# Gated cross-attention and a two-layer windowed-attention transformer over sixteen batches

A Trainium2 kernel in raw Bass, and a series of changes to it. Each change is traced through the code, then its result is given.

The kernel issues explicit instruction streams for the five engines, and four of them (tensor, scalar, vector, GpSimd) walk the same software pipeline of steps from `FIRST` to `LAST`, each working in a step on batches at fixed offsets. A cross-attention stage handles the 16 batches in pairs, then 32 batch-layer items run through attention, and the feed-forward part runs once per group of four. The eight PSUM banks have fixed names (`QB`, `KB`, `VB`, `TQ`, `TK`, `SA`, `SB`, `OB`) and are shared by the three stages, while many SBUF tiles exist twice and are chosen by `m.j`. All order between engines, and much of the order within one, comes from counting semaphores that are raised on completion and awaited with `wait_ge` or `passed`.

## The inputs

The reference program's inputs, by name, type and shape:

~~~text
x: float32 [16, 128, 128]
ctx_768: float32 [16, 120, 96]
g_xattn: float32 [1]
g_ffn: float32 [1]
L0_xattn_ln1_g: float32 [128]
L0_xattn_ln1_b: float32 [128]
L0_xattn_ln2_g: float32 [96]
L0_xattn_ln2_b: float32 [96]
L0_xattn_Wq: float32 [128, 128]
L0_xattn_bq: float32 [128]
L0_xattn_Wk: float32 [96, 128]
L0_xattn_bk: float32 [128]
L0_xattn_Wv: float32 [96, 128]
L0_xattn_bv: float32 [128]
L0_xattn_Wo: float32 [128, 128]
L0_xattn_bo: float32 [128]
L0_ffn_wqkv: float32 [2, 128, 1536]
L0_ffn_q_scale: float32 [2, 64]
L0_ffn_k_scale: float32 [2, 64]
L0_ffn_wo: float32 [2, 512, 128]
L0_ffn_ln_g: float32 [2, 128]
L0_ffn_ln_b: float32 [2, 128]
L0_ffn_w1: float32 [2, 128, 682]
L0_ffn_b1: float32 [2, 682]
L0_ffn_w2: float32 [2, 341, 128]
L0_ffn_b2: float32 [2, 128]
~~~

## The kernel

This version passes the check below. Parts that the changes do not touch are left out, as marked.

~~~python
from contextlib import ExitStack
import numpy as np
import concourse.bass as bass
from concourse import mybir
F32 = mybir.dt.float32
F32R = mybir.dt.float32r
ALU = mybir.AluOpType
ACT = mybir.ActivationFunctionType
AX = mybir.AxisListType
B, N, D = 16, 128, 128
NC, DC = 120, 96
HEADS, DH, W = 8, 64, 64
INNER = HEADS * DH
PAIRS = HEADS // 2
DEPTH = 2
HID = int(D * 4 * 2 / 3)
CH = [(0, 128), (128, 128), (256, HID - 256)]
GB = 4
NG = B // GB
XB = 2
NX = B // XB
ALL = DEPTH * B
KC = DC + 1
EPS = 1e-5
FAR = 1e30
LN_SCALE = 2.0 ** 16
LN_BACK = 8.0 * float(np.log(2.0))
# ... lines 28 to 46 left out
def build(nc, x, ctx_768, g_xattn, g_ffn, ln1_g, ln1_b, ln2_g, ln2_b, Wq, bq, Wk, bk, Wv, bv, Wo, bo,
          wqkv, q_scale, k_scale, wo, ln_g, ln_b, w1, b1, w2, b2, rot, mask, ident, out):
    ctx = ExitStack()
    with ctx:
        def sb(name, shape, dt=F32):
            return ctx.enter_context(nc.sbuf_tensor(name, shape, dt))
        def sem(name):
            return ctx.enter_context(nc.semaphore(name))
        def sem2(name):
            return [sem(name + "0"), sem(name + "1")]
        def sb2(name, shape, dt=F32):
            return [sb(name + "0", shape, dt), sb(name + "1", shape, dt)]
# ... lines 59 to 81 left out
        w1_raw = sb("w1_raw", [D, DEPTH, 2 * HID])
        w1g = sb("w1g", [D, DEPTH, 2 * HID])
        w2_raw = sb("w2_raw", [128, DEPTH, 3, D])
        lgb = sb("lgb", [128, 3, DEPTH])
        b1_raw = sb("b1_raw", [128, DEPTH, 6])
        b1_all = sb("b1_all", [128, DEPTH, 6])
        qks = sb("qks", [128, DEPTH, 2, DH])
        ctab = sb("ctab", [128, DEPTH, 2, DH])
        stab = sb("stab", [128, DEPTH, 2, DH])
        xt = sb("xt", [N, B, D])
        ct = sb("ct", [NC, B, DC])
        xs = sb("xs", [D, B, N + 1])
        hn = sb("hn", [D, B, N])
        zx = hn
        h_hi, h_lo = sb("h_hi", [D, B, N], F32R), sb("h_lo", [D, B, N], F32R)
        bst = sb("bst", [128, NX, 2 * XB, 6])
        mv, lnv, r1 = sb("mv", [128, NX, 2 * XB, 2]), sb("lnv", [128, NX, 2 * XB]), sb("r1", [128, NX, 2 * XB])
        x1T, c1T = sb("x1T", [D, XB * N]), sb("c1T", [KC, XB, NC])
        xtT, xv = sb("xtT", [KC, XB, N]), sb("xv", [NC, XB, D])
        xp, xpT = sb("xp", [N, XB, NC]), sb("xpT", [NC, XB, N])
        nmx, nmb, xsum, xri = (sb(n, [128, XB]) for n in ("nmx", "nmb", "xsum", "xri"))
        bst2, mv2 = sb("bst2", [128, XB, 6]), sb("mv2", [128, XB, 2])
        lnv2, r2 = sb("lnv2", [128, XB]), sb("r2", [128, XB])
        zo = sb("zo", [N, XB, D])
        sqr = sb2("sqr", [N, 2 * INNER])
        ss, ssc, lns, rr = (sb2(n, [N, 2 * HEADS]) for n in ("ss", "ssc", "lns", "rr"))
        cs, sn = sb2("cs", [N, 2 * INNER]), sb2("sn", [N, 2 * INNER])
        qT, kT = sb2("qT", [128, PAIRS, N]), sb2("kT", [128, PAIRS, N])
        vv = sb2("vv", [N, INNER])
        pp = sb2("pp", [128, 2, PAIRS, 128])
        nm, psum_, pri = (sb2(n, [128, HEADS]) for n in ("nm", "psum_", "pri"))
# ... lines 113 to 118 left out
        ps = ctx.enter_context(nc.psum_tensor("ps", [128, 8, 512], F32))
        QB, KB, VB, TQ, TK, SA, SB, OB = range(8)
        Y, DEV, VAR = slice(0, N), slice(N, 2 * N), slice(2 * N, 3 * N)
# ... lines 122 to 127 left out
        cst_v, cen_ok, tanh_done, tab_done = (sem(n) for n in ("cst_v", "cen_ok", "tanh_done", "tab_done"))
        wT_ps, wT_done, fold_ps, fold_done = (sem(n) for n in ("wT_ps", "wT_done", "fold_ps", "fold_done"))
        whi_done, wlo_done, layer_w1, b1_ps, b1_done = (sem(n) for n in ("whi_done", "wlo_done", "layer_w1", "b1_ps", "b1_done"))
        x_st, x_rs, x_z, x_zc, x_zT, x_cT, x_1T, x_c1T = (
            sem(n) for n in ("x_st", "x_rs", "x_z", "x_zc", "x_zT", "x_cT", "x_1T", "x_c1T"))
        x_t_ps, x_t, x_v_ps, x_v, x_s, x_nm, x_p, x_ri = (
            sem(n) for n in ("x_t_ps", "x_t", "x_v_ps", "x_v", "x_s", "x_nm", "x_p", "x_ri"))
        x_pT_ps, x_pT, x_y_ps, x_res, x_st2, x_rs2, x_z2, x_T2, x_out = (
            sem(n) for n in ("x_pT_ps", "x_pT", "x_y_ps", "x_res", "x_st2", "x_rs2", "x_z2", "x_T2", "x_out"))
# ... lines 137 to 140 left out
        tq_done, tk_done, aq_done, ak_done, mk_done = (sem(n) for n in ("tq_done", "tk_done", "aq_done", "ak_done", "mk_done"))
        qT_ps, kT_ps, qT_ready, kT_ready, v_ready = (sem(n) for n in ("qT_ps", "kT_ps", "qT_ready", "kT_ready", "v_ready"))
        s_ps = sem("s_ps")
        nm_done, p_done, ri_ready, pn_ready, pt_ps, pt_ready = (
            sem2(n) for n in ("nm_done", "p_done", "ri_ready", "pn_ready", "pt_ps", "pt_ready"))
        o_ps, oT_ready, y_ps, x_upd = (sem(n) for n in ("o_ps", "oT_ready", "y_ps", "x_upd"))
        m_ps, d2_ready, var_ps, lnl_done, rstd_ready, hn_ready = (
            sem(n) for n in ("m_ps", "d2_ready", "var_ps", "lnl_done", "rstd_ready", "hn_ready"))
        ha_ps, hg_ps, gl_ready, u_ready = (
            [sem(f"{n}{c}") for c in range(3)] for n in ("ha_ps", "hg_ps", "gl_ready", "u_ready"))
        f_acc, f_upd, fh_hi, fh_lo, f_T, f_out, stored = (
            sem(n) for n in ("f_acc", "f_upd", "fh_hi", "fh_lo", "f_T", "f_out", "stored"))
        class Batch:
            def __init__(self, i):
                self.i = i
                self.j = i % 2
                self.layer = i // B
                self.b = i % B
        class Step:
            def __init__(self, n):
                self.n = n
            def at(self, d):
                return Batch(self.n + d)
            def on(self, d):
                return 0 <= self.n + d < ALL
            def pair(self, d):
                i = self.n + d
                return i // XB if 0 <= i < B and i % XB == XB - 1 else None
            def group(self, d):
                i = self.n + d
                return i // GB if 0 <= i < ALL and i % GB == GB - 1 else None
        FIRST, LAST = -16, ALL + 4
        def pipeline(step, before={}):
            for n in range(FIRST, LAST + 1):
                before.get(n, lambda: None)()
                step(Step(n))
        def passed(eng, s, value):
            if value > 0:
                eng.wait_ge(s, value)
        def apart(s, value, k):
            nc.vector.wait_ge(s, value)
            nc.vector.memset(mark_v[:, k:k + 1], 0.0)
        def h_of(b):
            return xs[:, bass.ds(b, 1), 0:N].rearrange("p o n -> p (o n)")
        def halves(t, b, nb):
            return t[0:64, bass.ds(b, nb), 0:N], t[64:128, bass.ds(b, nb), 1:N + 1]
        def wcols(layer, part):
            return slice((layer * 3 + part) * INNER, (layer * 3 + part + 1) * INNER)
        XCH = ((0, 2), (2, 4), (4, 8), (8, 16))
        CCH = ((0, 2), (2, 8), (8, 16))
        @block.sync
        def _(sp):
            def rows(t, src, ch):
                return t[:, ch[0]:ch[1], :], src[ch[0]:ch[1]].rearrange("b n d -> n b d")
            sp.dma_start(*rows(xt, x, XCH[0])).then_inc(ld_x[0], 16)
            sp.dma_start(idn[:], ident).then_inc(ld_id, 16)
            sp.dma_start(wq_s[:], Wq).then_inc(ld_xw, 16)
            sp.dma_start(wo_s[:], Wo).then_inc(ld_xw, 16)
            sp.dma_start(*rows(xt, x, XCH[1])).then_inc(ld_x[1], 16)
            sp.dma_start(*rows(xt, x, XCH[2])).then_inc(ld_x[2], 16)
            sp.dma_start(*rows(ct, ctx_768, CCH[1])).then_inc(ld_c[1], 16)
            sp.dma_start(wqkv_raw[:, 0, :], wqkv[0]).then_inc(ld_w[0], 16)
            sp.dma_start(*rows(xt, x, XCH[3])).then_inc(ld_x[3], 16)
            sp.dma_start(*rows(ct, ctx_768, CCH[2])).then_inc(ld_c[2], 16)
            sp.dma_start(w1_raw[:], w1.rearrange("l d n -> d l n")).then_inc(ld_ffn, 16)
            for k, v in enumerate((ln_g, ln_b, b2)):
# ... lines 207 to 217 left out
            for g in range(NG):
                sp.wait_ge(f_out, g + 1)
                sp.dma_start(out[g * GB:(g + 1) * GB].rearrange("b n d -> n b d"), xt[:, g * GB:(g + 1) * GB, :]).then_inc(stored, 16)
            sp.wait_ge(stored, 16 * NG)
        @block.gpsimd
        def _(pool):
            pool.dma_start(ct[:, 0:2, :], ctx_768[0:2].rearrange("b n d -> n b d")).then_inc(ld_c[0], 16)
            pool.dma_start(rott[:], rot).then_inc(ld_small, 16)
            pool.dma_start(qks[:, :, 0, :], q_scale.partition_broadcast(128)).then_inc(ld_small, 16)
            pool.dma_start(qks[:, :, 1, :], k_scale.partition_broadcast(128)).then_inc(ld_small, 16)
            pool.dma_start(msk[:], mask).then_inc(ld_small, 16)
            T = nc.gpsimd.tensor_tensor
# ... lines 230 to 235 left out
            def weights_low(layer, k):
                part = (1, 0, 2)[k]
                pool.wait_ge(whi_done, layer * 3 + k + 1)
                T(wqkv_lo[:, wcols(layer, part)], raw_flat[:, wcols(layer, part)], wqkv_hi[:, wcols(layer, part)].bitcast(F32),
                  ALU.subtract).then_inc(wlo_done, 1)
# ... lines 241 to 246 left out
            def token_low(p):
                pool.wait_ge(xh_hi, p + 1)
                at = slice(p * XB, p * XB + XB)
                T(h_lo[:, at, :], xs[:, at, 0:N], h_hi[:, at, :].bitcast(F32), ALU.subtract).then_inc(xh_lo, 1)
            def group_low(g):
                pool.wait_ge(fh_hi, g + 1)
                at = slice(g * GB, g * GB + GB)
                T(h_lo[:, at, :], xs[:, at, 0:N], h_hi[:, at, :].bitcast(F32), ALU.subtract).then_inc(fh_lo, 1)
            def normalise(m, a):
                pool.wait_ge(ri_ready[a], m.i + 1)
                T(pp[m.j][:, a, :, :], pp[m.j][:, a, :, :],
                  pri[m.j][:, a * 4:a * 4 + 4].unsqueeze(2).to_broadcast([128, PAIRS, 128]), ALU.mult).then_inc(pn_ready[a], 1)
            def rotate(m, s):
                part = slice(s * INNER, (s + 1) * INNER)
                pool.wait_ge((tq_done, tk_done)[s], m.i + 1)
                T(cs[m.j][:, part], cs[m.j][:, part], sn[m.j][:, part], ALU.add).then_inc((aq_done, ak_done)[s], 1)
            def unit_k(m):
                k = cs[m.j][:, INNER:2 * INNER].rearrange("p (h d) -> p h d", d=DH)
                pool.wait_ge(ak_done, m.i + 1)
                pool.wait_ge(r_ready, m.i + 1)
                T(k, k, rr[m.j][:, HEADS:2 * HEADS].unsqueeze(2).to_broadcast([128, HEADS, DH]), ALU.mult).then_inc(mk_done, 1)
            def clamped(m):
                pool.wait_ge(redq_done, m.i + 1)
                pool.wait_ge(redk_done, m.i + 1)
                nc.gpsimd.tensor_scalar(ssc[m.j][:], ss[m.j][:], 1e-24, None, ALU.max).then_inc(ss_ready, 1)
            def step(s):
# ... lines 273 to 280 left out
                if s.on(1):
                    normalise(s.at(1), 0)
                if s.group(-5) is not None and s.group(-5) < NG:
                    group_low(s.group(-5))
                if s.pair(6) is not None:
# ... lines 286 to 294 left out
        def _(pe):
            mm, tr = nc.tensor.matmul, nc.tensor.transpose
            def pairs_by(i):
                return min(max((i + 1) // XB, 0), NX)
            def groups_by(i):
                return min(max((i + 1) // GB, 0), 2 * NG)
            def weights_turned():
                pe.wait_ge(ld_id, 16)
# ... lines 303 to 324 left out
            def qkv(m, part):
                whi, wlo = wqkv_hi[:, wcols(m.layer, part)], wqkv_lo[:, wcols(m.layer, part)]
                hi, lo = h_hi[:, m.b, :], h_lo[:, m.b, :]
                mm(ps[:, part, :], hi, whi, start=True, stop=False)
                mm(ps[:, part, :], hi, wlo, start=False, stop=False)
                mm(ps[:, part, :], lo, whi, start=False, stop=True).then_inc((q_ps, k_ps, v_ps)[part], 1)
            def project_k(m):
                if m.b == 0:
                    pe.wait_ge(wlo_done, 3 * m.layer + 1)
                if m.layer == 0 and m.b % XB == 0:
                    pe.wait_ge(xh_lo, m.b // XB + 1)
                if m.layer == 1 and m.b % GB == 0:
                    pe.wait_ge(fh_lo, m.b // GB + 1)
                passed(pe, tk_done, m.i)
                if m.i <= B:
                    passed(pe, x_res, XB * pairs_by(m.i + 3))
                qkv(m, 1)
            def project_q(m):
                if m.b == 0:
                    pe.wait_ge(wlo_done, 3 * m.layer + 2)
                passed(pe, tq_done, m.i)
                if m.i <= B:
                    passed(pe, x_1T, pairs_by(m.i + 5))
                passed(pe, f_upd, 2 * groups_by(m.i - 6))
                qkv(m, 0)
            def project_v(m):
                if m.b == 0:
                    pe.wait_ge(wlo_done, 3 * m.layer + 3)
                passed(pe, v_ready, m.i)
                if m.i <= B:
                    passed(pe, x_t, pairs_by(m.i + 7))
                passed(pe, u_ready[2], groups_by(m.i - 3))
                qkv(m, 2)
            def tokens_T(p):
                n = p * XB + XB - 1 - 9
                pe.wait_ge(x_z, XB * p + XB)
                passed(pe, tq_done, n + 4)
                passed(pe, x_1T, p)
                passed(pe, f_upd, 2 * groups_by(n - 2))
                for i in range(XB):
                    last = tr(ps[:, QB, i * 128:i * 128 + 128], zx[:, p * XB + i, :], idn[:])
                last.then_inc(x_zT, 1)
            def context_T(p):
                n = p * XB + XB - 1 - 8
                pe.wait_ge(x_zc, XB * p + XB)
                passed(pe, nm_done[1], n + 2)
                passed(pe, x_pT, p)
                for i in range(XB):
                    last = tr(ps[0:DC, SB, i * NC:(i + 1) * NC], ct[:, p * XB + i, :], idn[0:NC, 0:NC])
                last.then_inc(x_cT, 1)
            def query_in(p):
                n = p * XB + XB - 1 - 8
                if p == 0:
                    pe.wait_ge(fold_done, 3)
                pe.wait_ge(x_1T, p + 1)
                passed(pe, v_ready, n + 1)
                passed(pe, x_t, p)
                passed(pe, gl_ready[1], groups_by(n - 2))
                mm(ps[0:KC, VB, 0:XB * N], mq[:], x1T[:], start=True, stop=True).then_inc(x_t_ps, 1)
            def context_scores(p):
                n = p * XB + XB - 1 - 8
                pe.wait_ge(x_t, p + 1)
                pe.wait_ge(x_c1T, p + 1)
                passed(pe, u_ready[1], groups_by(n - 2))
                for i in range(XB):
                    last = mm(ps[:, SB, i * NC:(i + 1) * NC], xtT[:, i, :], c1T[:, i, :], start=True, stop=True)
                last.then_inc(x_s, 1)
            def values_in(p):
                n = p * XB + XB - 1 - 8
                passed(pe, kT_ready, n + 3)
                passed(pe, x_out, 2 * p)
                passed(pe, u_ready[0], groups_by(n - 2))
                for i in range(XB):
                    last = mm(ps[0:NC, TK, i * D:(i + 1) * D], c1T[:, i, :], wvo[:], start=True, stop=True)
                last.then_inc(x_v_ps, 1)
            def probs_T(p):
                pe.wait_ge(x_p, XB * p + XB)
                for i in range(XB):
                    last = tr(ps[0:NC, SB, i * N:(i + 1) * N], xp[:, i, :], idn[:])
                last.then_inc(x_pT_ps, 1)
            def mix(p):
# ... lines 406 to 411 left out
                last.then_inc(x_y_ps, 1)
            def out_T(p):
                n = p * XB + XB - 1 - 8
                pe.wait_ge(x_z2, XB * p + XB)
                passed(pe, pt_ready[1], n + 2)
                passed(pe, x_v, p + 1)
                for i in range(XB):
                    last = tr(ps[:, TK, i * N:(i + 1) * N], zo[:, i, :], idn[:])
                last.then_inc(x_T2, 1)
            def rows_q(m):
                pe.wait_ge(aq_done, m.i + 1)
                passed(pe, pt_ready[0], m.i - 1)
                passed(pe, gl_ready[0], groups_by(m.i - 4))
                for c in range(PAIRS):
                    last = tr(ps[:, TQ, c * 128:(c + 1) * 128], cs[m.j][:, c * 128:(c + 1) * 128], idn[:])
                last.then_inc(qT_ps, 1)
            def rows_k(m):
                pe.wait_ge(mk_done, m.i + 1)
                passed(pe, pt_ready[1], m.i - 1)
                if m.i < B:
                    passed(pe, x_out, 2 * pairs_by(m.i + 5))
                passed(pe, u_ready[0], groups_by(m.i - 4))
                for c in range(PAIRS):
                    last = tr(ps[:, TK, c * 128:(c + 1) * 128], cs[m.j][:, INNER + c * 128:INNER + (c + 1) * 128], idn[:])
                last.then_inc(kT_ps, 1)
            def scores_(m):
                pe.wait_ge(qT_ready, m.i + 1)
                pe.wait_ge(kT_ready, m.i + 1)
                passed(pe, nm_done[0], m.i)
                passed(pe, nm_done[1], m.i)
                if m.i < B:
                    passed(pe, x_pT, pairs_by(m.i + 6))
                passed(pe, u_ready[1], groups_by(m.i - 4))
                passed(pe, f_out, groups_by(m.i - 7) - NG)
                for c in range(PAIRS):
                    for a in range(2):
                        r = slice(a * 64, a * 64 + 64)
                        last = mm(ps[:, SA + a, c * 128:(c + 1) * 128], qT[m.j][r, c, :], kT[m.j][r, c, :], start=True, stop=True)
                last.then_inc(s_ps, 1)
            def weights_T(m, a):
                pe.wait_ge(pn_ready[a], m.i + 1)
                passed(pe, (qT_ready, kT_ready)[a], min(m.i + 2, ALL))
                if a == 1 and m.i < B:
                    passed(pe, x_v, pairs_by(m.i + 7))
                for c in range(PAIRS):
                    last = tr(ps[:, TQ + a, c * 128:(c + 1) * 128], pp[m.j][:, a, c, :], idn[:])
                last.then_inc(pt_ps[a], 1)
            def attend(m):
                passed(pe, hn_ready, m.i)
                if m.i == 0:
                    pe.wait_ge(b1_done, 3)
                pe.wait_ge(v_ready, m.i + 1)
                pe.wait_ge(pt_ready[0], m.i + 1)
                pe.wait_ge(pt_ready[1], m.i + 1)
# ... lines 466 to 478 left out
            def deviation(m):
                if m.i == 0:
                    pe.wait_ge(cen_ok, 1)
                pe.wait_ge(x_upd, 2 * m.i + 2)
                mm(ps[:, OB, DEV], cen[:], h_of(m.b), start=True, stop=True).then_inc(m_ps, 1)
            def variance(m):
                pe.wait_ge(d2_ready, m.i + 1)
                mm(ps[:, OB, VAR], ones[:], dsq[:], start=True, stop=True).then_inc(var_ps, 1)
            def hidden(g, c, s, bank):
                o, m = CH[c]
                layer, b = g // NG, (g % NG) * GB
                hg = hn[:, b:b + GB, :].rearrange("p b n -> p (b n)")
                mm(ps[0:m, bank, :], w1g[:, layer, s * HID + o:s * HID + o + m], hg, start=True, stop=True).then_inc(
                    (ha_ps, hg_ps)[s][c], 1)
            def gate_in_1(g):
                n = g * GB + GB - 1 + 2
                if g % NG == 0:
                    pe.wait_ge(layer_w1, g // NG + 1)
                pe.wait_ge(hn_ready, GB * g + GB)
                pe.wait_ge(v_ready, min(n + 1, ALL))
                hidden(g, 1, 1, VB)
            def value_in_0(g):
                n = g * GB + GB - 1 + 2
                pe.wait_ge(pt_ready[1], min(n + 1, ALL))
                passed(pe, x_out, 2 * pairs_by(n + 7))
                hidden(g, 0, 0, TK)
            def gate_in_0(g):
                n = g * GB + GB - 1 + 2
                pe.wait_ge(pt_ready[0], min(n + 1, ALL))
                hidden(g, 0, 1, TQ)
            def value_in_1(g):
                n = g * GB + GB - 1 + 2
                pe.wait_ge(nm_done[1], min(n + 2, ALL))
                passed(pe, x_c1T, pairs_by(n + 8))
                passed(pe, f_out, groups_by(n - 6) - NG)
                hidden(g, 1, 0, SB)
            def gate_in_2(g):
                n = g * GB + GB - 1 + 2
                pe.wait_ge(tq_done, min(n + 4, ALL))
                passed(pe, x_1T, pairs_by(n + 8))
                hidden(g, 2, 1, QB)
            def value_in_2(g):
                n = g * GB + GB - 1 + 2
                pe.wait_ge(gl_ready[1], g + 1)
                passed(pe, x_t, pairs_by(n + 8))
                hidden(g, 2, 0, VB)
            def back(g, c):
                o, m = CH[c]
                pe.wait_ge(u_ready[c], g + 1)
                if c == 0:
                    pe.wait_ge(gl_ready[2], g + 1)
                mm(ps[:, QB, :], w2_raw[0:m, g // NG, c, :], uu[0:m, c, :], start=(c == 0), stop=(c == 2)).then_inc(f_acc, 1)
            def final_T(g):
                n = g * GB + GB - 1 + 5
                pe.wait_ge(f_upd, 2 * g + 2)
                pe.wait_ge(nm_done[1], min(n + 2, ALL))
                passed(pe, u_ready[1], groups_by(n - 2))
                passed(pe, f_out, g - NG)
                for i in range(GB):
                    last = tr(ps[:, SB, i * 128:(i + 1) * 128], stg[:, i, :], idn[:])
                last.then_inc(f_T, 1)
            def step(s):
                p8, g2, g5 = s.pair(8), s.group(-2), s.group(-5)
                if p8 is not None:
                    context_T(p8)
                if g2 is not None:
                    gate_in_1(g2)
                    value_in_0(g2)
                    gate_in_0(g2)
                if p8 is not None:
                    query_in(p8)
                if g2 is not None:
                    value_in_1(g2)
                    gate_in_2(g2)
                    value_in_2(g2)
                if s.on(2):
                    rows_k(s.at(2))
                if g5 is not None and g5 >= NG:
                    final_T(g5)
                if g2 is not None:
                    back(g2, 0)
                if s.on(2):
                    rows_q(s.at(2))
                if p8 is not None:
                    context_scores(p8)
                if s.on(0):
                    out_proj(s.at(0))
                if g2 is not None:
                    back(g2, 1)
                if p8 is not None:
                    values_in(p8)
                if s.pair(9) is not None:
                    tokens_T(s.pair(9))
                if g2 is not None:
                    back(g2, 2)
                if s.on(1):
                    project_v(s.at(1))
                if p8 is not None:
                    probs_T(p8)
                if s.on(0):
                    deviation(s.at(0))
                if s.on(1):
                    weights_T(s.at(1), 1)
                if p8 is not None:
                    mix(p8)
                if s.on(0):
                    variance(s.at(0))
                if s.on(2):
                    scores_(s.at(2))
                if s.on(1):
                    weights_T(s.at(1), 0)
                if s.on(4):
                    project_q(s.at(4))
                if p8 is not None:
                    out_T(p8)
                if s.on(5):
                    project_k(s.at(5))
                if s.on(1):
                    attend(s.at(1))
            weights_turned()
            weights_folded()
            pipeline(step, before={-5: bias_fold})
        @block.scalar
        def _(act):
            A = nc.scalar.activation
            act.dma_start(wk_s[:], Wk).then_inc(ld_xw, 16)
            act.dma_start(wv_s[:], Wv).then_inc(ld_xw, 16)
            for k, v in enumerate((ln1_g, ln1_b, ln2_g, ln2_b, bq)):
                n = v.shape[0]
                act.dma_start(cols[0:n, k:k + 1], v.rearrange("(p o) -> p o", o=1)).then_inc(ld_cols, 16)
# ... lines 609 to 617 left out
            def weights_high(layer, k):
                part = (1, 0, 2)[k]
                act.wait_ge(ld_w[layer], 16)
                A(wqkv_hi[:, wcols(layer, part)], raw_flat[:, wcols(layer, part)], ACT.Copy).then_inc(whi_done, 1)
            def norms(p):
                act.wait_ge(x_st, 8 * p + 8)
                A(lnv[:, p, 0:XB], mv[:, p, 0:XB, 1], ACT.Ln, bias=eps2t[:], scale=1.0 + EPS).then_inc(x_rs, 1)
                A(lnv[0:NC, p, XB:2 * XB], mv[0:NC, p, XB:2 * XB, 1], ACT.Ln, bias=epst[0:NC, :]).then_inc(x_rs, 1)
                act.wait_ge(x_rs, 3 * p + 2)
                A(r1[:, p, :], lnv[:, p, :], ACT.Exp, scale=-0.5).then_inc(x_rs, 1)
            def tokens_affine(p):
                act.wait_ge(x_zT, p + 1)
                A(x1T[:], ps[:, QB, 0:XB * N], ACT.Identity, scale=cols[:, 0:1], bias=cols[:, 1:2]).then_inc(x_1T, 1)
            def context_affine(p):
                act.wait_ge(x_cT, p + 1)
                A(c1T[0:DC, :, :].rearrange("p b n -> p (b n)"), ps[0:DC, SB, 0:XB * NC], ACT.Identity, scale=cols[0:DC, 2:3],
                  bias=cols[0:DC, 3:4]).then_inc(x_c1T, 1)
            def query_out(p):
                act.wait_ge(x_t_ps, p + 1)
                A(xtT[:].rearrange("p b n -> p (b n)"), ps[0:KC, VB, 0:XB * N], ACT.Identity, bias=mb[:]).then_inc(x_t, 1)
            def context_exps(p):
                act.wait_ge(x_nm, 2 * p + 2)
                for i in range(XB):
                    A(xp[:, i, :], ps[:, SB, i * NC:(i + 1) * NC], ACT.Exp, bias=nmb[:, i:i + 1], scale=float(D) ** -0.5,
                      accum_out=xsum[:, i:i + 1]).then_inc(x_p, 1)
            def values_out(p):
                act.wait_ge(x_v_ps, p + 1)
                A(xv[:].rearrange("p b n -> p (b n)"), ps[0:NC, TK, 0:XB * D], ACT.Copy).then_inc(x_v, 1)
            def probs_out(p):
                act.wait_ge(x_pT_ps, p + 1)
                A(xpT[:].rearrange("p b n -> p (b n)"), ps[0:NC, SB, 0:XB * N], ACT.Copy).then_inc(x_pT, 1)
            def norm_out(p):
                act.wait_ge(x_st2, 2 * XB * p + 2 * XB)
                A(lnv2[:], mv2[:, :, 1], ACT.Ln, bias=epst[:]).then_inc(x_rs2, 1)
                act.wait_ge(x_rs2, 2 * p + 1)
                A(r2[:], lnv2[:], ACT.Exp, scale=-0.5).then_inc(x_rs2, 1)
            def results(p):
                act.wait_ge(x_T2, p + 1)
                lo, hi = halves(xs, p * XB, XB)
                A(lo, ps[0:64, TK, 0:XB * N].rearrange("p (b n) -> p b n", b=XB), ACT.Copy).then_inc(x_out, 1)
                A(hi, ps[64:128, TK, 0:XB * N].rearrange("p (b n) -> p b n", b=XB), ACT.Copy).then_inc(x_out, 1)
            def squares(m, s):
                act.wait_ge((q_ps, k_ps)[s], m.i + 1)
                A(sqr[m.j][:, s * INNER:(s + 1) * INNER], ps[:, s, :], ACT.Square).then_inc((sqq_done, sqk_done)[s], 1)
            def lengths(m):
                act.wait_ge(ss_ready, m.i + 1)
                A(lns[m.j][:], ssc[m.j][:], ACT.Ln, scale=LN_SCALE).then_inc(ln_done, 1)
                act.wait_ge(ln_done, m.i + 1)
                A(rr[m.j][:], lns[m.j][:], ACT.Exp, scale=-0.5, bias=backt[:]).then_inc(r_ready, 1)
# ... lines 667 to 671 left out
            def weights_out(m, a):
                act.wait_ge(pt_ps[a], m.i + 1)
                A(pT[m.j][:, a, :, :].rearrange("p c n -> p (c n)"), ps[:, TQ + a, :], ACT.Copy).then_inc(pt_ready[a], 1)
            def heads_out(m):
                act.wait_ge(o_ps, m.i + 1)
                A(oT[m.j][:].rearrange("p c n -> p (c n)"), ps[:, OB, :], ACT.Copy).then_inc(oT_ready, 1)
            def q_rows(m):
                act.wait_ge(qT_ps, m.i + 1)
                A(qT[m.j][:].rearrange("p c n -> p (c n)"), ps[:, TQ, :], ACT.Copy).then_inc(qT_ready, 1)
            def dev_square(m):
                act.wait_ge(m_ps, m.i + 1)
                A(dsq[:], ps[:, OB, DEV], ACT.Square).then_inc(d2_ready, 1)
            def dev_rstd(m):
                act.wait_ge(var_ps, m.i + 1)
                A(lnl[:], ps[:, OB, VAR], ACT.Ln, bias=epst[:]).then_inc(lnl_done, 1)
                act.wait_ge(lnl_done, m.i + 1)
                A(rstd[:], lnl[:], ACT.Exp, scale=-0.5).then_inc(rstd_ready, 1)
            def gelu(g, c, bank):
                o, m = CH[c]
                act.wait_ge(hg_ps[c], g + 1)
                A(gl[0:m, c, :], ps[0:m, bank, :], ACT.Gelu, bias=b1_all[0:m, g // NG, 3 + c:4 + c]).then_inc(gl_ready[c], 1)
            def step(s):
                p8, g2 = s.pair(8), s.group(-2)
# ... lines 695 to 740 left out
            def first_high():
                for k in range(3):
                    weights_high(0, k)
# ... lines 744 to 746 left out
        def _(dve):
            V = nc.vector
# ... lines 749 to 753 left out
            V.memset(lnv[:], 0.0).then_inc(cst_v, 1)
            V.memset(c1T[DC:KC, :, :], 1.0).then_inc(cst_v, 1)
            V.memset(hot[:, 0:DC], 0.0).then_inc(cst_v, 1)
            V.memset(hot[:, DC:KC], 1.0).then_inc(cst_v, 1)
            def row(t, b):
                return t[:, bass.ds(b, 1), :].rearrange("p o d -> p (o d)")
            def stats(p):
                b = p * XB
                for k, ch in enumerate(XCH):
                    if b == ch[0]:
                        dve.wait_ge(ld_x[k], 16)
                for k, ch in enumerate(CCH):
                    if b == ch[0]:
                        dve.wait_ge(ld_c[k], 16)
                for i in range(XB):
                    V.bn_stats(bst[:, p, i, :], row(xt, b + i)).then_inc(x_st, 1)
                    V.bn_stats(bst[0:NC, p, XB + i, :], row(ct, b + i)).then_inc(x_st, 1)
                apart(x_st, 8 * p + 4, 2)
                for i in range(XB):
                    V.bn_aggr(mv[:, p, i, :], bst[:, p, i, :]).then_inc(x_st, 1)
                    V.bn_aggr(mv[0:NC, p, XB + i, :], bst[0:NC, p, XB + i, :]).then_inc(x_st, 1)
            def normed(p):
                dve.wait_ge(x_rs, 3 * p + 3)
                for i in range(XB):
                    V.tensor_scalar(zx[:, p * XB + i, :], row(xt, p * XB + i), mv[:, p, i, 0:1], r1[:, p, i:i + 1],
                                    ALU.subtract, ALU.mult).then_inc(x_z, 1)
            def turned():
                dve.wait_ge(wT_ps, 1)
                V.tensor_copy(wT[:, 0:D + DC], ps[:, OB, 0:D + DC]).then_inc(wT_done, 1)
                V.tensor_copy(wT[:, D + KC:D + KC + DC], ps[:, OB, D + KC:D + KC + DC]).then_inc(wT_done, 1)
            def folded():
                dve.wait_ge(tanh_done, 1)
                dve.wait_ge(fold_ps, 1)
                V.tensor_copy(mq[:], ps[:, TQ, 0:KC]).then_inc(fold_done, 1)
                V.tensor_copy(mb[:], ps[0:KC, TQ, KC:KC + 1]).then_inc(fold_done, 1)
                V.tensor_scalar(wvo[:], ps[0:KC, TQ, D:2 * D], tg[0:KC, 0:1], None, ALU.mult).then_inc(fold_done, 1)
            def centring():
                V.tensor_tensor(cen[:], idn[:], ones[:], ALU.subtract).then_inc(cen_ok, 1)
            def maxima(p):
                dve.wait_ge(x_s, p + 1)
                V.tensor_reduce(nmx[:], ps[:, SB, 0:XB * NC].rearrange("p (b n) -> p b n", b=XB), AX.X, ALU.max).then_inc(x_nm, 1)
                dve.wait_ge(x_nm, 2 * p + 1)
                V.tensor_scalar(nmb[:], nmx[:], -float(D) ** -0.5, None, ALU.mult).then_inc(x_nm, 1)
            def context_sums(p):
                dve.wait_ge(x_p, XB * p + XB)
                V.reciprocal(xri[:], xsum[:]).then_inc(x_ri, 1)
            def residual(p):
                dve.wait_ge(x_ri, p + 1)
                dve.wait_ge(x_y_ps, p + 1)
                for i in range(XB):
                    V.scalar_tensor_tensor(out=row(xt, p * XB + i), in0=ps[:, KB, i * D:(i + 1) * D], scalar=xri[:, i:i + 1],
                                           in1=row(xt, p * XB + i), op0=ALU.mult, op1=ALU.add).then_inc(x_res, 1)
                apart(x_res, XB * p + XB, 3)
                for i in range(XB):
                    V.bn_stats(bst2[:, i, :], row(xt, p * XB + i)).then_inc(x_st2, 1)
                apart(x_st2, 2 * XB * p + XB, 4)
                for i in range(XB):
                    V.bn_aggr(mv2[:, i, :], bst2[:, i, :]).then_inc(x_st2, 1)
            def stack_in(p):
                dve.wait_ge(x_rs2, 2 * p + 2)
                for i in range(XB):
                    V.tensor_scalar(zo[:, i, :], row(xt, p * XB + i), mv2[:, i, 0:1], r2[:, i:i + 1],
                                    ALU.subtract, ALU.mult).then_inc(x_z2, 1)
            def token_high(p):
                dve.wait_ge(x_out, 2 * p + 2)
                at = slice(p * XB, p * XB + XB)
                V.tensor_copy(h_hi[:, at, :], xs[:, at, 0:N]).then_inc(xh_hi, 1)
            def group_high(g):
                dve.wait_ge(f_upd, 2 * g + 2)
                at = slice(g * GB, g * GB + GB)
                V.tensor_copy(h_hi[:, at, :], xs[:, at, 0:N]).then_inc(fh_hi, 1)
# ... lines 825 to 830 left out
            def w1_in():
                dve.wait_ge(ld_ffn, 16 * 7)
                for l in range(DEPTH):
                    V.tensor_scalar(w1g[:, l, :], w1_raw[:, l, :], lgb[:, 0, l:l + 1], None, ALU.mult).then_inc(layer_w1, 1)
            def heads(t, s):
                return t[:, s * INNER:(s + 1) * INNER].rearrange("p (h d) -> p h d", d=DH)
# ... lines 837 to 849 left out
            def squared(m, s):
                dve.wait_ge((sqq_done, sqk_done)[s], m.i + 1)
                V.tensor_reduce(ss[m.j][:, s * HEADS:(s + 1) * HEADS], heads(sqr[m.j], s), AX.X, ALU.add).then_inc(
                    (redq_done, redk_done)[s], 1)
            def maxima_(m, a):
# ... lines 855 to 858 left out
                for c in range(PAIRS):
                    h = 2 * c + a
                    last = V.tensor_tensor_reduce(out=pp[m.j][:, a, c, :], in0=ps[:, SA + a, c * 128:(c + 1) * 128], in1=msk[:],
                                                  scale=rr[m.j][:, h:h + 1], scalar=3e38, op0=ALU.add, op1=ALU.min,
                                                  accum_out=nm[m.j][:, a * 4 + c:a * 4 + c + 1])
                last.then_inc(nm_done[a], 1)
            def inverse(m, a):
                dve.wait_ge(p_done[a], PAIRS * m.i + PAIRS)
                V.reciprocal(pri[m.j][:, a * 4:a * 4 + 4], psum_[m.j][:, a * 4:a * 4 + 4]).then_inc(ri_ready[a], 1)
            def k_rows(m):
                dve.wait_ge(kT_ps, m.i + 1)
                V.tensor_copy(kT[m.j][:].rearrange("p c n -> p (c n)"), ps[:, TK, :]).then_inc(kT_ready, 1)
            def v_rows(m):
                dve.wait_ge(v_ps, m.i + 1)
                V.tensor_copy(vv[m.j][:], ps[:, VB, :]).then_inc(v_ready, 1)
            def attn_residual(m):
                dve.wait_ge(y_ps, m.i + 1)
# ... lines 876 to 878 left out
            def normed_h(m):
                dve.wait_ge(rstd_ready, m.i + 1)
                V.tensor_tensor(hn[:, m.b, :], ps[:, OB, DEV], rstd[:], ALU.mult).then_inc(hn_ready, 1)
            def gate(g, c, bank):
                o, m = CH[c]
                dve.wait_ge(gl_ready[c], g + 1)
                dve.wait_ge(ha_ps[c], g + 1)
                V.scalar_tensor_tensor(out=uu[0:m, c, :], in0=ps[0:m, bank, :], scalar=b1_all[0:m, g // NG, c:c + 1],
                                       in1=gl[0:m, c, :], op0=ALU.add, op1=ALU.mult).then_inc(u_ready[c], 1)
            def update(g):
                layer, b = g // NG, (g % NG) * GB
                dve.wait_ge(f_acc, 3 * g + 3)
                for t, q in zip(halves(xs, b, GB), (0, 64)):
                    V.scalar_tensor_tensor(out=t if layer == 0 else stg[q:q + 64, :, :],
                                           in0=ps[q:q + 64, QB, :].rearrange("p (b n) -> p b n", b=GB),
                                           scalar=lgb[q:q + 64, 2, layer:layer + 1], in1=t, op0=ALU.add, op1=ALU.add).then_inc(f_upd, 1)
            def result(g):
                dve.wait_ge(f_T, g - NG + 1)
                b = (g - NG) * GB
                V.scalar_tensor_tensor(out=xt[:, b:b + GB, :], in0=ps[:, SB, :].rearrange("p (b n) -> p b n", b=GB),
                                       scalar=tg[:, 1:2], in1=xt[:, b:b + GB, :], op0=ALU.mult, op1=ALU.add).then_inc(f_out, 1)
            def step(s):
                p8, g2, g5, g6 = s.pair(8), s.group(-2), s.group(-5), s.group(-6)
# ... lines 902 to 904 left out
                if s.on(3):
                    turns(s.at(3), 0)
                if g6 is not None and g6 < NG:
                    group_high(g6)
                if g2 is not None:
# ... lines 910 to 928 left out
                if s.pair(14) is not None:
                    normed(s.pair(14))
                if s.on(1):
                    inverse(s.at(1), 0)
                if g5 is not None and g5 >= NG:
                    result(g5)
                if s.on(4):
                    turns(s.at(4), 1)
                    squared(s.at(4), 1)
                if p8 is not None:
                    context_sums(p8)
                if g2 is not None:
                    update(g2)
                if p8 is not None:
                    residual(p8)
                if s.on(1):
                    v_rows(s.at(1))
                if s.on(0):
                    normed_h(s.at(0))
                if p8 is not None:
                    stack_in(p8)
            def early():
                dve.wait_ge(ld_id, 16)
                dve.wait_ge(cst_v, 9)
                centring()
                turned()
            pipeline(step, before={-12: early, -9: folded, -4: bias_sum, -2: w1_in})
_INS = ["x", "ctx_768", "g_xattn", "g_ffn"] + ["L0_xattn_" + n for n in (
    "ln1_g", "ln1_b", "ln2_g", "ln2_b", "Wq", "bq", "Wk", "bk", "Wv", "bv", "Wo", "bo")] + ["L0_ffn_" + n for n in (
    "wqkv", "q_scale", "k_scale", "wo", "ln_g", "ln_b", "w1", "b1", "w2", "b2")]
def kernel(**inputs):
    import concourse.bacc as _bacc
    from concourse.bass_utils import run_bass_kernel_spmd as _run
    nc = _bacc.Bacc("TRN2", target_bir_lowering=False, num_devices=1)
    given = {n: np.ascontiguousarray(inputs[n]) for n in _INS}
    given |= dict(zip(("rot_table", "window_masks", "identity"), tables()))
    arrays, args = {}, []
    for name, a in given.items():
        arrays[f"in_{name}_dram"] = a
        args.append(nc.dram_tensor(f"in_{name}_dram", a.shape, mybir.dt.from_np(a.dtype), kind="ExternalInput").ap())
    args.append(nc.dram_tensor("out_0_dram", (B, N, D), F32, kind="ExternalOutput").ap())
# ... lines 970 to 973 left out
~~~

## The check

Each version is built for the chip and then run in the instruction-level simulator with its race detector on. The run must end, and the outputs must be finite and agree with the reference within bounds. A version can fail by a data race (a PSUM bank conflict among them), a semaphore race, a deadlock, NaN or inf, wrong values, a read of memory that it has not written, or a refusal by the build. The simulator fills memory that was never written with NaN and refuses most reads of bytes that still belong to an earlier tile.

## Change 1, to the kernel above

~~~diff
--- before.py
+++ after.py
@@ -532,8 +532,6 @@
                 n = g * GB + GB - 1 + 5
                 pe.wait_ge(f_upd, 2 * g + 2)
                 pe.wait_ge(nm_done[1], min(n + 2, ALL))
-                passed(pe, u_ready[1], groups_by(n - 2))
-                passed(pe, f_out, g - NG)
                 for i in range(GB):
                     last = tr(ps[:, SB, i * 128:(i + 1) * 128], stg[:, i, :], idn[:])
                 last.then_inc(f_T, 1)
~~~

The change removes from `final_T` its waits on `u_ready[1]` and `f_out`, leaving those on `f_upd` and `nm_done[1]` before the transposes into bank `SB`. Two things are to be checked: whether every `gate` read of `SB` for chunk 1 is complete before `final_T` writes that bank, and whether `result` of the previous group has finished reading `SB` by then.

`value_in_1(g)` fills `SB` in step 4g+5, and `gate` of chunk 1 reads it and raises `u_ready[1]` to g+1. In that same step the tensor engine issues `back(g, 1)`, which has its own `pe.wait_ge(u_ready[c], g + 1)`. `final_T(g)` comes in step 4g+8, three steps further down the same instruction stream, and `value_in_1(g + 1)` only in step 4g+9. The removed count was `groups_by(4g+6)`, again g+1, so the tensor engine has already waited for exactly that value. The chunk 1 reads are complete.

`result(g - 1)` raises `f_out` to g-4, after `final_T(g - 1)` of step 4g+4. For g = 4 the removed count is 0 and nothing was awaited. For g = 5, 6 and 7, `value_in_1(g)` in step 4g+5 still has `passed(pe, f_out, groups_by(n - 6) - NG)`, with `groups_by(4g-1)` = g, which gives 1, 2 and 3. `final_T(g)` follows that wait, so the previous `result` has left `SB`. Both removed waits repeated earlier ones.

Verdict: it passes the check.

Result: the version passed the check.

## Change 2, on top of change 1

~~~diff
--- before.py
+++ after.py
@@ -510,7 +510,6 @@
                 n = g * GB + GB - 1 + 2
                 pe.wait_ge(nm_done[1], min(n + 2, ALL))
                 passed(pe, x_c1T, pairs_by(n + 8))
-                passed(pe, f_out, groups_by(n - 6) - NG)
                 hidden(g, 1, 0, SB)
             def gate_in_2(g):
                 n = g * GB + GB - 1 + 2
~~~

The change removes from `value_in_1` its wait on `f_out`, leaving those on `nm_done[1]` and `x_c1T` before the matmul into bank `SB`. Two things are to be checked: whether `result` has finished reading the last `final_T` output in `SB` before `value_in_1` overwrites it, and whether the remaining `nm_done[1]` wait covers the last `maxima_` read of `SB`.

`final_T(g - 1)` writes `SB` in step 4g+4, and `result(g - 1)` reads it and raises `f_out` to g-4. In that step `scores_` of batch 4g+6 follows, with `passed(pe, f_out, groups_by(m.i - 7) - NG)`. For g = 5 and 6 those are batches 26 and 30, with counts 1 and 2, so `value_in_1` one step later is covered.

For g = 7, `final_T(6)` stands in step 32, where `s.on(2)` would mean batch 34 and is false. The last `scores_`, batch 31, awaited only `f_out` 2, whereas `result(6)` makes it 3. `value_in_1(7)` in step 33 follows `gate_in_1`, whose `hn_ready` 32 comes from `normed_h` of batch 31 in vector step 31, ahead of `result(6)` in step 32.

The `nm_done[1]` wait is `min(35, 32)` = 32 and covers every `maxima_` read, but not `result`. The matmul into `SB` and the vector read of `SB` by `result(6)` are therefore unordered: a conflict on one PSUM bank.

Verdict: it fails with a data race.

Result: the version failed with a data race.

~~~text
PsumBankConflict: PSUM bank conflict (core 0): PE WRITE(ps) and the earlier DVE READ(ps) both use PSUM bank 6, partitions 0-31, and nothing orders them: the earlier instruction is DVE instruction #1318 and engine PE is only synchronized with DVE instructions through #1317. Two engines may not access one 2048-byte PSUM bank within the same 32-partition quadrant at the same time, reads included and whether or not their bytes overlap (here partitions 0-127 on DVE and 0-127 on PE): the bank is one single-ported RAM per partition and the hardware does not arbitrate. On trn2 the NEFF runs to completion and NRT reports TRAINIUM_NC_ERROR_TYPE_PSUM_COLLISION (NRT_EXEC_COMPLETED_WITH_ERR, code 1004), a colliding read can return corrupted data and a colliding Activation or DVE write is mostly dropped; measured for every pairing of a PE write, an Activation read or write and a DVE read or write in one block, clean across quadrants and across banks. Order the two with a semaphore wait, or put them on different banks. (neuron-cc's scheduler fences such pairs, in a pass concourse does not run; Tile serializes the accesses to each PSUM bank.)
[cut]
~~~

## Change 3, to the kernel above

~~~diff
--- before.py
+++ after.py
@@ -352,8 +352,8 @@
                     pe.wait_ge(wlo_done, 3 * m.layer + 3)
                 passed(pe, v_ready, m.i)
                 if m.i <= B:
-                    passed(pe, x_t, pairs_by(m.i + 7))
-                passed(pe, u_ready[2], groups_by(m.i - 3))
+                    passed(pe, x_t, pairs_by(m.i + 6))
+                passed(pe, u_ready[2], groups_by(m.i - 4))
                 qkv(m, 2)
             def tokens_T(p):
                 n = p * XB + XB - 1 - 9
@@ -377,7 +377,7 @@
                 if p == 0:
                     pe.wait_ge(fold_done, 3)
                 pe.wait_ge(x_1T, p + 1)
-                passed(pe, v_ready, n + 1)
+                passed(pe, v_ready, n + 2)
                 passed(pe, x_t, p)
                 passed(pe, gl_ready[1], groups_by(n - 2))
                 mm(ps[0:KC, VB, 0:XB * N], mq[:], x1T[:], start=True, stop=True).then_inc(x_t_ps, 1)
@@ -495,7 +495,7 @@
                 if g % NG == 0:
                     pe.wait_ge(layer_w1, g // NG + 1)
                 pe.wait_ge(hn_ready, GB * g + GB)
-                pe.wait_ge(v_ready, min(n + 1, ALL))
+                pe.wait_ge(v_ready, min(n + 2, ALL))
                 hidden(g, 1, 1, VB)
             def value_in_0(g):
                 n = g * GB + GB - 1 + 2
@@ -571,8 +571,6 @@
                     tokens_T(s.pair(9))
                 if g2 is not None:
                     back(g2, 2)
-                if s.on(1):
-                    project_v(s.at(1))
                 if p8 is not None:
                     probs_T(p8)
                 if s.on(0):
@@ -587,10 +585,12 @@
                     scores_(s.at(2))
                 if s.on(1):
                     weights_T(s.at(1), 0)
+                if p8 is not None:
+                    out_T(p8)
+                if s.on(2):
+                    project_v(s.at(2))
                 if s.on(4):
                     project_q(s.at(4))
-                if p8 is not None:
-                    out_T(p8)
                 if s.on(5):
                     project_k(s.at(5))
                 if s.on(1):
@@ -941,8 +941,9 @@
                     update(g2)
                 if p8 is not None:
                     residual(p8)
-                if s.on(1):
-                    v_rows(s.at(1))
+                    stack_in(p8)
+                if s.on(2):
+                    v_rows(s.at(2))
                 if s.on(0):
                     normed_h(s.at(0))
                 if p8 is not None:
~~~

The change issues `project_v` and `v_rows` one step earlier, moves `out_T` ahead of `project_v`, adds a `stack_in` call after `residual`, and adjusts the waits around bank `VB`. Two things are to be checked: whether `v_rows` writes `vv[m.j]` only after `attend` has read its earlier contents, and whether `stack_in` raises `x_z2` by exactly `XB` per pair, as `out_T` counts.

`vv` has two buffers, so `v_rows(s.at(2))` in step n reuses the one of batch n. `attend` of batch n closes tensor step n-1. `v_rows` waits for `v_ps` to reach n+3, raised by the last matmul of `project_v` for batch n+2 in step n. The Trainium skill's page "TensorE: Matmul & The Clock Gate" states that matmuls start and end in program order, so `attend` has read the buffer by then.

`stack_in` raises `x_z2` once for each of `XB` = 2 tiles. The step calls it after `residual(p8)` and again under the `if p8 is not None:` that remains at its end, so a pair adds 4. Pair 0 falls in step -7, where `s.on(2)` and `s.on(0)` are false, so the two calls are adjacent. Both wait only for `x_rs2` 2, and no wait separates the two writes of `zo[:, 0, :]`: a race on `zo`.

That overlap stores equal bytes, so by itself it changes no value. The count is a second fault: `x_z2` is 4 after pair 0, just what `out_T(1)` awaits. It bites from step -5 on, later.

Verdict: it fails with a data race.

Result: the version failed with a data race.

~~~text
RaceCondition: Single-core race (core 0)
WRITE(zo) without proper synchronization with prior op WRITE(zo) which is DVE instruction #80, but this WRITE is only synchronized with DVE instructions through #79.
Prior Instruction I-5015 : DVE TensorScalarPtr wait:S[x_rs2]>=2 out=[dt.float32@zo_set:[[256, 128], [1, 128]]] in=[dt.float32@xt_set:[[2048, 128], [1, 128]], dt.float32@mv2_set:[[4, 128], [1, 1]], dt.float32@r2_set:[[2, 128], [1, 1]]] op0=AluOpType.subtract reverse0=False op1=AluOpType.mult reverse1=False apply_transpose=False is_tensor_scalar_addr=False is_scalar_tensor_tensor=False is_tensor_tensor_scan=False negate_second_output=False  update:S[x_z2]++1
[cut]
~~~

## Change 4, to the kernel above

This one passes the check and is taken as given; some later changes start from it.

~~~diff
--- before.py
+++ after.py
@@ -352,8 +352,8 @@
                     pe.wait_ge(wlo_done, 3 * m.layer + 3)
                 passed(pe, v_ready, m.i)
                 if m.i <= B:
-                    passed(pe, x_t, pairs_by(m.i + 7))
-                passed(pe, u_ready[2], groups_by(m.i - 3))
+                    passed(pe, x_t, pairs_by(m.i + 6))
+                passed(pe, u_ready[2], groups_by(m.i - 4))
                 qkv(m, 2)
             def tokens_T(p):
                 n = p * XB + XB - 1 - 9
@@ -495,7 +495,7 @@
                 if g % NG == 0:
                     pe.wait_ge(layer_w1, g // NG + 1)
                 pe.wait_ge(hn_ready, GB * g + GB)
-                pe.wait_ge(v_ready, min(n + 1, ALL))
+                pe.wait_ge(v_ready, min(n + 2, ALL))
                 hidden(g, 1, 1, VB)
             def value_in_0(g):
                 n = g * GB + GB - 1 + 2
@@ -571,8 +571,6 @@
                     tokens_T(s.pair(9))
                 if g2 is not None:
                     back(g2, 2)
-                if s.on(1):
-                    project_v(s.at(1))
                 if p8 is not None:
                     probs_T(p8)
                 if s.on(0):
@@ -587,10 +585,12 @@
                     scores_(s.at(2))
                 if s.on(1):
                     weights_T(s.at(1), 0)
+                if p8 is not None:
+                    out_T(p8)
+                if s.on(2):
+                    project_v(s.at(2))
                 if s.on(4):
                     project_q(s.at(4))
-                if p8 is not None:
-                    out_T(p8)
                 if s.on(5):
                     project_k(s.at(5))
                 if s.on(1):
@@ -941,12 +941,11 @@
                     update(g2)
                 if p8 is not None:
                     residual(p8)
-                if s.on(1):
-                    v_rows(s.at(1))
+                    stack_in(p8)
+                if s.on(2):
+                    v_rows(s.at(2))
                 if s.on(0):
                     normed_h(s.at(0))
-                if p8 is not None:
-                    stack_in(p8)
             def early():
                 dve.wait_ge(ld_id, 16)
                 dve.wait_ge(cst_v, 9)
~~~

## Change 5, to the kernel above

~~~diff
--- before.py
+++ after.py
@@ -352,8 +352,8 @@
                     pe.wait_ge(wlo_done, 3 * m.layer + 3)
                 passed(pe, v_ready, m.i)
                 if m.i <= B:
-                    passed(pe, x_t, pairs_by(m.i + 7))
-                passed(pe, u_ready[2], groups_by(m.i - 3))
+                    passed(pe, x_t, pairs_by(m.i + 6))
+                passed(pe, u_ready[2], groups_by(m.i - 4))
                 qkv(m, 2)
             def tokens_T(p):
                 n = p * XB + XB - 1 - 9
@@ -587,10 +587,12 @@
                     scores_(s.at(2))
                 if s.on(1):
                     weights_T(s.at(1), 0)
+                if p8 is not None:
+                    out_T(p8)
+                if s.on(2):
+                    project_v(s.at(2))
                 if s.on(4):
                     project_q(s.at(4))
-                if p8 is not None:
-                    out_T(p8)
                 if s.on(5):
                     project_k(s.at(5))
                 if s.on(1):
~~~

The change adds a `project_v(s.at(2))` call after `out_T`, which moves ahead of `project_q`, and lowers the `x_t` and `u_ready[2]` counts in `project_v`. Two things are to be checked: whether `v_ps` rises once per batch, as the wait in `v_rows` counts, and whether each `project_v` writes `VB` only after the bank's previous contents have been read.

`project_v(s.at(1))` stays after `back(g2, 2)`, so each batch is projected twice and `v_ps` rises twice per batch. Step -2 projects batch 0 (`v_ps` 1). Step -1 projects batch 0 again (2) and then batch 1 (3). Step 0 projects batch 1 again (4). `v_rows` is still called once per batch and awaits `m.i + 1`: 1 for batch 0 in step -1 and 2 for batch 1 in step 0.

In step -1, `v_rows` of batch 0 stands behind `residual(3)`, whose `x_y_ps` 4 comes from `mix(3)`, issued after the second projection of batch 0, so the two are ordered. In step 0 `s.pair(8)` is None and there is no `residual`. The count 2 that `v_rows` of batch 1 awaits was reached by batch 0's second projection in step -1.

The second projection of batch 1 awaits `v_ready` 1 and `x_t` 4, neither raised by `v_rows` of batch 1. Its matmuls write `VB`, the first with `start=True`, while the vector copy reads the bank, with nothing between them.

Verdict: it fails with a data race.

Result: the version failed with a data race.

~~~text
PsumBankConflict: PSUM bank conflict (core 0): DVE READ(ps) and the earlier PE WRITE(ps) both use PSUM bank 2, partitions 0-31, and nothing orders them: the earlier instruction is PE instruction #180 and engine DVE is only synchronized with PE instructions through #175. Two engines may not access one 2048-byte PSUM bank within the same 32-partition quadrant at the same time, reads included and whether or not their bytes overlap (here partitions 0-127 on PE and 0-127 on DVE): the bank is one single-ported RAM per partition and the hardware does not arbitrate. On trn2 the NEFF runs to completion and NRT reports TRAINIUM_NC_ERROR_TYPE_PSUM_COLLISION (NRT_EXEC_COMPLETED_WITH_ERR, code 1004), a colliding read can return corrupted data and a colliding Activation or DVE write is mostly dropped; measured for every pairing of a PE write, an Activation read or write and a DVE read or write in one block, clean across quadrants and across banks. Order the two with a semaphore wait, or put them on different banks. (neuron-cc's scheduler fences such pairs, in a pass concourse does not run; Tile serializes the accesses to each PSUM bank.)
[cut]
~~~

## Change 6, on top of change 1

~~~diff
--- before.py
+++ after.py
@@ -94,7 +94,7 @@
         hn = sb("hn", [D, B, N])
         zx = hn
         h_hi, h_lo = sb("h_hi", [D, B, N], F32R), sb("h_lo", [D, B, N], F32R)
-        bst = sb("bst", [128, NX, 2 * XB, 6])
+        bst = sb("bst", [128, 2 * XB, 6])
         mv, lnv, r1 = sb("mv", [128, NX, 2 * XB, 2]), sb("lnv", [128, NX, 2 * XB]), sb("r1", [128, NX, 2 * XB])
         x1T, c1T = sb("x1T", [D, XB * N]), sb("c1T", [KC, XB, NC])
         xtT, xv = sb("xtT", [KC, XB, N]), sb("xv", [NC, XB, D])
@@ -374,8 +374,6 @@
                 last.then_inc(x_cT, 1)
             def query_in(p):
                 n = p * XB + XB - 1 - 8
-                if p == 0:
-                    pe.wait_ge(fold_done, 3)
                 pe.wait_ge(x_1T, p + 1)
                 passed(pe, v_ready, n + 1)
                 passed(pe, x_t, p)
@@ -510,7 +508,6 @@
                 n = g * GB + GB - 1 + 2
                 pe.wait_ge(nm_done[1], min(n + 2, ALL))
                 passed(pe, x_c1T, pairs_by(n + 8))
-                passed(pe, f_out, groups_by(n - 6) - NG)
                 hidden(g, 1, 0, SB)
             def gate_in_2(g):
                 n = g * GB + GB - 1 + 2
@@ -631,6 +628,8 @@
                 A(c1T[0:DC, :, :].rearrange("p b n -> p (b n)"), ps[0:DC, SB, 0:XB * NC], ACT.Identity, scale=cols[0:DC, 2:3],
                   bias=cols[0:DC, 3:4]).then_inc(x_c1T, 1)
             def query_out(p):
+                if p == 0:
+                    act.wait_ge(fold_done, 3)
                 act.wait_ge(x_t_ps, p + 1)
                 A(xtT[:].rearrange("p b n -> p (b n)"), ps[0:KC, VB, 0:XB * N], ACT.Identity, bias=mb[:]).then_inc(x_t, 1)
             def context_exps(p):
@@ -764,12 +763,12 @@
                     if b == ch[0]:
                         dve.wait_ge(ld_c[k], 16)
                 for i in range(XB):
-                    V.bn_stats(bst[:, p, i, :], row(xt, b + i)).then_inc(x_st, 1)
-                    V.bn_stats(bst[0:NC, p, XB + i, :], row(ct, b + i)).then_inc(x_st, 1)
+                    V.bn_stats(bst[:, i, :], row(xt, b + i)).then_inc(x_st, 1)
+                    V.bn_stats(bst[0:NC, XB + i, :], row(ct, b + i)).then_inc(x_st, 1)
                 apart(x_st, 8 * p + 4, 2)
                 for i in range(XB):
-                    V.bn_aggr(mv[:, p, i, :], bst[:, p, i, :]).then_inc(x_st, 1)
-                    V.bn_aggr(mv[0:NC, p, XB + i, :], bst[0:NC, p, XB + i, :]).then_inc(x_st, 1)
+                    V.bn_aggr(mv[:, p, i, :], bst[:, i, :]).then_inc(x_st, 1)
+                    V.bn_aggr(mv[0:NC, p, XB + i, :], bst[0:NC, XB + i, :]).then_inc(x_st, 1)
             def normed(p):
                 dve.wait_ge(x_rs, 3 * p + 3)
                 for i in range(XB):
~~~

The change drops the pair dimension of `bst`, moves the `fold_done` wait from `query_in` to `query_out`, and removes the `f_out` wait from `value_in_1`. Two things are to be checked: whether `bn_stats` of one pair overwrites `bst` only after `bn_aggr` of the previous pair has read it, and whether `folded` has written `mq` before `query_in` reads it.

`stats` writes `bst` with four `bn_stats`, each raising `x_st`, then `apart(x_st, 8 * p + 4, 2)`, then four `bn_aggr` read it and bring `x_st` to 8p+8. Before the `bn_stats` of pair 1 the function waits only for `ld_x[1]` and `ld_c[1]`. With the pair dimension gone, its first `bn_stats` writes `bst[:, 0, :]`, which `bn_aggr` of pair 0 reads. The last count awaited in `stats` is 4, which covers the `bn_stats` of pair 0 and none of its `bn_aggr`. `normed(0)` in step -13 awaits `x_rs` 3, which follows those reads, but `FIRST` = -16 fits `stats(0)` there and `stats(1)` in step -14, ahead of it. The write is then not ordered after the read: a race on `bst`.

`folded` writes `mq` under the first of three `fold_done` increments. `query_in(0)` keeps `x_1T` 1, which goes back through `tokens_affine` and `tokens_T` to `normed(0)` in step -13, ahead of `folded` at -9. The new wait in `query_out` is on the scalar engine and does not hold back the matmul that reads `mq`: a second fault.

A third is `value_in_1(7)`, which no longer awaits `result(6)` on `SB`. Pair 1's statistics must precede `normed(1)` in step -11; the others come in steps -7 and 33, so `bst` is met first.

Verdict: it fails with a data race.

Result: the version failed with a data race.

~~~text
RaceCondition: Single-core race (core 0)
WRITE(bst) without proper synchronization with prior op READ(bst) which is DVE instruction #15, but this WRITE is only synchronized with DVE instructions through #13.
Prior Instruction I-4914 : DVE BNStatsAggregate out=[dt.float32@mv_set:[[64, 128], [1, 2]]] in=[dt.float32@bst_set:[[24, 128], [1, 6]]]  update:S[x_st]++1
Current Instruction I-4920 : DVE BNStats wait:S[ld_c1]>=16 out=[dt.float32@bst_set:[[24, 128], [1, 6]]] in=[dt.float32@xt_set+256:[[2048, 128], [1, 128]]]  update:S[x_st]++1
~~~

## Change 7, on top of change 4

~~~diff
--- before.py
+++ after.py
@@ -377,7 +377,7 @@
                 if p == 0:
                     pe.wait_ge(fold_done, 3)
                 pe.wait_ge(x_1T, p + 1)
-                passed(pe, v_ready, n + 1)
+                passed(pe, v_ready, n + 2)
                 passed(pe, x_t, p)
                 passed(pe, gl_ready[1], groups_by(n - 2))
                 mm(ps[0:KC, VB, 0:XB * N], mq[:], x1T[:], start=True, stop=True).then_inc(x_t_ps, 1)
@@ -495,7 +495,7 @@
                 if g % NG == 0:
                     pe.wait_ge(layer_w1, g // NG + 1)
                 pe.wait_ge(hn_ready, GB * g + GB)
-                pe.wait_ge(v_ready, min(n + 2, ALL))
+                pe.wait_ge(v_ready, min(n + 1, ALL))
                 hidden(g, 1, 1, VB)
             def value_in_0(g):
                 n = g * GB + GB - 1 + 2
~~~

The change raises the `v_ready` count awaited in `query_in` from `n + 1` to `n + 2` and lowers the one in `gate_in_1` from `n + 2` to `n + 1`. Two things are to be checked: whether `v_rows` of batch `n + 1` has read `VB` before `gate_in_1` overwrites it, and whether `v_ready` can reach `n + 2` while the tensor engine waits in `query_in`.

`gate_in_1(g)` runs in step n = 4g+5. The last projection in `VB` is batch n+1, issued in tensor step n-1, and `v_ready` n+1 reaches only to batch n. For g up to 6, tensor step n-1 ends with `attend` of batch n, which has `passed(pe, hn_ready, m.i)`, so `hn_ready` n. That comes from `normed_h` of batch n-1, which vector step n-1 issues after `v_rows(s.at(2))` of batch n+1. The Trainium skill's page "PSUM — Partial Sum Buffer" calls the VectorE queue strict FIFO, so `v_rows` has read `VB`. For g = 7, n is 33 and `min(34, 32)` is 32, every batch.

`query_in(p)` runs in step n = 2p-7 and needs `v_rows` of batch n+1. Its `project_v` stands in tensor step n-1, ahead of the wait. For n = 1, 3, 5 and 7 the same `attend` wait has already let `v_ready` reach n+2. For n = -1 the count is 1, from `v_rows` of batch 0, fed by `project_v` in step -2. For smaller n the count is negative and `passed` emits nothing. The count is always reached.

Verdict: it passes the check.

Result: the version passed the check.

## Change 8, on top of change 4

~~~diff
--- before.py
+++ after.py
@@ -377,7 +377,7 @@
                 if p == 0:
                     pe.wait_ge(fold_done, 3)
                 pe.wait_ge(x_1T, p + 1)
-                passed(pe, v_ready, n + 1)
+                passed(pe, v_ready, n + 2)
                 passed(pe, x_t, p)
                 passed(pe, gl_ready[1], groups_by(n - 2))
                 mm(ps[0:KC, VB, 0:XB * N], mq[:], x1T[:], start=True, stop=True).then_inc(x_t_ps, 1)
@@ -571,6 +571,8 @@
                     tokens_T(s.pair(9))
                 if g2 is not None:
                     back(g2, 2)
+                if s.on(1):
+                    project_v(s.at(1))
                 if p8 is not None:
                     probs_T(p8)
                 if s.on(0):
~~~

The change raises the `v_ready` count awaited in `query_in` to `n + 2` and adds a `project_v(s.at(1))` call after `back(g2, 2)`. Two things are to be checked: whether `v_ready` can reach `n + 2` while the tensor engine waits in `query_in`, and whether the `v_ps` increments and `VB` writes of `project_v` match one `v_rows` per batch.

`query_in(p)` runs in step n = 2p-7. For `v_ready` n+2 it needs `v_rows` of batch n+1, in vector step n-1, whose `project_v(s.at(2))` stands in tensor step n-1. At n = -1 that is `v_ready` 1, from batch 0 projected in step -2. Nothing behind `query_in` is needed, so the count is reached.

The added call projects every batch a second time, one step after `project_v(s.at(2))`. Step -2 projects batch 0 (`v_ps` 1). Step -1 first projects batch 0 again (2) and, after `out_T(3)`, batch 1 (3). `v_rows` of batch 1, in vector step -1, awaits `v_ps` 2, which batch 0's second projection has supplied. It stands right behind `stack_in(3)`.

On the tensor side `out_T(3)` awaits `x_z2` 8, the end of `stack_in(3)`, and `project_v` of batch 1 then awaits `v_ready` 1 and `x_t` 4. None of these is raised by `v_rows` of batch 1. That copy reads `VB`, still holding batch 0, while the first matmul of batch 1 writes the bank: an unordered pair on one PSUM bank.

Verdict: it fails with a data race.

Result: the version failed with a data race.

~~~text
PsumBankConflict: PSUM bank conflict (core 0): PE WRITE(ps) and the earlier DVE READ(ps) both use PSUM bank 2, partitions 0-31, and nothing orders them: the earlier instruction is DVE instruction #213 and engine PE is only synchronized with DVE instructions through #212. Two engines may not access one 2048-byte PSUM bank within the same 32-partition quadrant at the same time, reads included and whether or not their bytes overlap (here partitions 0-127 on DVE and 0-127 on PE): the bank is one single-ported RAM per partition and the hardware does not arbitrate. On trn2 the NEFF runs to completion and NRT reports TRAINIUM_NC_ERROR_TYPE_PSUM_COLLISION (NRT_EXEC_COMPLETED_WITH_ERR, code 1004), a colliding read can return corrupted data and a colliding Activation or DVE write is mostly dropped; measured for every pairing of a PE write, an Activation read or write and a DVE read or write in one block, clean across quadrants and across banks. Order the two with a semaphore wait, or put them on different banks. (neuron-cc's scheduler fences such pairs, in a pass concourse does not run; Tile serializes the accesses to each PSUM bank.)
[cut]
~~~
